# A change to a kernel

A Trainium2 kernel in raw Bass. Each change is traced through the code before it is run; then its result is given, and at the end why.

## The inputs

From the reference program:

~~~python
kernel_name = 'mk_xattn_seq_d1_seqx_r2_9019f8'
~~~

The reference program's inputs, by name, type and shape:

~~~text
x: float32 [8, 1024, 1024]
ctx_2048: float32 [8, 64, 1024]
mask_BxS2_bf1: bool [8, 64]
L0_xattn_Wq: float32 [1024, 1024]
L0_xattn_Wk: float32 [1024, 1024]
L0_xattn_Wv: float32 [1024, 1024]
L0_xattn_Wo: float32 [1024, 1024]
L0_xattn_ln_gamma: float32 [1024]
L0_xattn_ln_beta: float32 [1024]
L0_xattn_gate: float32 [1]
~~~

## The kernel

This version passes the check below. Parts that the changes do not touch are left out, as marked.

~~~python
from contextlib import ExitStack
import concourse.bass as bass
from concourse import mybir
ALU = mybir.AluOpType
ACT = mybir.ActivationFunctionType
AX = mybir.AxisListType
F32 = mybir.dt.float32
F32R = mybir.dt.float32r
U8 = mybir.dt.uint8
P = 128
EPS = 1e-5
HEAD = 64
BIG = 2.0 ** 100
KIB = 1024
def xattn_kernel(nc, x, x_t, ctx_x, mask, wq_b, wk_t, wv_t, wo_t, gamma, beta, gate, out):
    rows, D = x.shape
    B, S = mask.shape
    T = rows // B
    NC = D // P
    CT = B * S // P
    HC = NC // 2
    HD = D // 2
    HT = 512
    assert T == 1024 and D == 1024 and B == 8 and S == 64
    ROUNDS = 2 * B
    STEPS = 14 * ROUNDS
    P1, P5, P6, P3, P7, P2, P4 = range(7)
    QW = 256
    PROBS = 12
    m_scr = nc.dram_tensor("m_scratch", [B, D, D], F32, kind="Internal").ap()
    s_scr = nc.dram_tensor("s_scratch", [rows, D], F32, kind="Internal").ap()
    v_scr = nc.dram_tensor("v_scratch", [2, B * S, D], F32, kind="Internal").ap()
    wo_scr = nc.dram_tensor("wo_split_scratch", [7, P, 2, HC, HD], F32, kind="Internal").ap()
    with ExitStack() as ctx:
# ... lines 35 to 37 left out
        def at(name, kib, shape, dt=F32):
            return nc.alloc_sbuf_tensor_at(name, shape, dt, offset=origin + kib * KIB)
        def sb(name, shape, dt=F32):
            return ctx.enter_context(nc.sbuf_tensor(name, shape, dt))
        def sem(name):
            return ctx.enter_context(nc.semaphore(name))
        def sems(name, n):
            return [sem(f"{name}{i}") for i in range(n)]
# ... lines 46 to 53 stand in the diff
        v_diag = at("v_diag", 120, [P, 2, NC, P], F32R)
        probs = [at("probs0", 200, [P, 9, HT]), at("probs1", 128, [P, 3, HT])]
        wo_quarter = at("wo_quarter", 200, [P, 2, 4, QW])
        wo_sum = at("wo_sum", 208, [P, 4, QW])
        wo_ring = at("wo_ring", 212, [P, 3, 2, QW], F32R)
# ... lines 59 to 65 stand in the diff
        m_stage = [at("m_stage0", 184, [P, B, HD]), at("m_stage1", 152, [P, B, HD]), at("m_stage2", 168, [P, B, HD])]
        ident = sb("ident", [P, P])
        ones_row = sb("ones_row", [P, P], F32R)
        mask_mov = sb("mask_mov", [P, NC, S], F32R)
        mask_off = nc.sbuf_base - NC * S * 4
        mask_f = nc.alloc_sbuf_tensor_at("mask_f", [P, B, S], F32, offset=mask_off)
        mask_u8 = sb("mask_u8", [P, B, S], U8)
        gamma_s = sb("gamma_s", [P, NC])
# ... lines 74 to 83 stand in the diff
        v_scale = sb("v_scale", [P, CT])
        neg_max = sb("neg_max", [P, 2, 8])
        row_sum = sb("row_sum", [P, 2, 8])
        row_rec = sb("row_rec", [P, 2, 8])
        consts_in = sem("consts_in")
        ident_zero = sem("ident_zero")
        ident_made = sem("ident_made")
# ... lines 91 to 102 stand in the diff
        ctx_lo_made = sem("ctx_lo_made")
        w_in = sems("w_in", 16)
        w_hi_made = sem("w_hi_made")
# ... lines 106 to 110 left out
        wo_quarter_in = sems("wo_quarter_in", 2)
# ... lines 112 to 114 left out
        wo_split_stored = sems("wo_split_stored", 3)
# ... lines 116 to 118 left out
        m_stored = sems("m_stored", 3)
        b22_in = sems("b22_in", 4)
        v_done = sem("v_done")
        v_hi_made = sem("v_hi_made")
        v_lo_made = sem("v_lo_made")
        v_stored = sems("v_stored", 2)
        x_in = sems("x_in", 3)
        b_in = sems("b_in", 3)
# ... lines 127 to 132 left out
        mask_made = sem("mask_made")
        item_done = sem("item_done")
        copied = sem("copied")
        added = sem("added")
        q_in = sems("q_in", 4)
        q_stored = sems("q_stored", 4)
        wo_part_in = sems("wo_part_in", 7)
        v_zeroed = sem("v_zeroed")
        v_in = sems("v_in", 4)
        s_in = sems("s_in", PROBS)
# ... lines 143 to 152 left out
        def wait(eng, s, value):
            if value > 0:
                eng.wait_ge(s, value)
# ... lines 156 to 166 left out
        def wait_item_used(eng, w):
            kind, half, c = OPS[w]
            if kind == "M":
                eng.wait_ge(m_done, 4 * (NC * half + c + 1))
            elif c == NC - 1:
                eng.wait_ge(k_done if kind == "K" else v_done, HC * (half + 1))
# ... lines 173 to 176 left out
        def weight_item(w):
            kind, half, c = OPS[w]
            src = {"K": wk_t, "M": wq_b, "V": wv_t}[kind]
# ... lines 180 to 183 left out
        TARGET = {P1: 0, P5: 3, P6: 1, P3: 1, P7: 3, P2: 0, P4: 2}
# ... lines 185 to 203 left out
        def wait_quad(eng, n, half):
# ... lines 205 to 207 left out
            else:
                eng.wait_ge(o_made, NC * (n - ROUNDS) + HC * (half + 1))
        def wait_pair_free(eng, y):
# ... lines 211 to 215 left out
            else:
                eng.wait_ge(a_lo_made, 7 * n + P4 + 1)
        REFILL = (8, 8, 9, 10, 11, 11, 12, 12, 13, 14, 16, 16, 17, 18)
        def wait_b(eng, rnd, slot):
            if rnd > 0:
                eng.wait_ge(b_in[slot], (32 if slot == 2 else 16) * rnd)
            elif slot == 2:
                for i in range(HC):
                    eng.wait_ge(b22_in[i], 16)
            else:
                for i in range(NC * slot, NC * slot + HC):
                    eng.wait_ge(m_stored[i % 3], 32 * (i // 3 + 1))
# ... lines 228 to 237 left out
        def wo_pieces(s):
            return [w for w in range(WO_PIECES) if wo_step(w) == s]
# ... lines 240 to 248 left out
        def quad_rows(ap, n, q):
            base = n % ROUNDS * HT
            rr, nh = q // 2, q % 2
            return ap[base:base + HT, :].rearrange("(g r i) d -> i r g d", g=2, r=2)[:, rr, :, nh * HD:(nh + 1) * HD]
# ... lines 253 to 271 left out
        def _(sp):
            def load_weight(w):
                wait(sp, w_lo_made, w - 15)
# ... lines 275 to 286 left out
            def store_wo_split(w):
                c, h = w // 7 // 2, w // 7 % 2
                sp.wait_ge(wo_lo_made, w + 1)
                sp.dma_start(wo_scr[WO_ORDER[w % 7], :, :, c, h * QW:(h + 1) * QW], wo_ring[:, w % 3].bitcast(F32)
                             ).then_inc(wo_split_stored[w % 3], 16)
            def load_x(y):
                n, half = y // 2, y % 2
                b, blk = n // 2, n % 2
                src = x_t[b * D + half * HD:b * D + (half + 1) * HD, blk * HT:(blk + 1) * HT]
                sp.dma_start(xq[:, y % 3], src.rearrange("(c p) t -> p c t", p=P)).then_inc(x_in[y % 3], 16)
            def load_b(slot, rnd, half, nh):
                src = m_scr[rnd, half * HD:(half + 1) * HD, nh * HD:(nh + 1) * HD]
                sp.dma_start(b_raw[:, slot], src.rearrange("(c p) n -> p c n", p=P)).then_inc(b_in[slot], 16)
            def store_m(i):
                half, c = i // NC, i % NC
                rows_, cols = slice(c * P, (c + 1) * P), slice(half * HD, (half + 1) * HD)
# ... lines 303 to 305 left out
                if half == 0 and c >= HC:
                    sp.dma_start(m_scr[0, rows_, cols], first).then_inc(m_stored[i % 3], 16)
                elif c < HC:
                    sp.dma_start(b_raw[:, half, c, :], first).then_inc(m_stored[i % 3], 16)
                else:
                    sp.dma_start(b_raw[:, 2, c - HC, :], first).then_inc(b22_in[c - HC], 16)
                sp.dma_start(m_scr[1:B, rows_, cols].rearrange("b p n -> p b n"), m_stage[i % 3][:, 1:B]
                             ).then_inc(m_stored[i % 3], 16)
            def store_v(half):
# ... lines 315 to 322 stand in the diff
            sp.dma_start(gate_s[:], gate.partition_broadcast(P)).then_inc(consts_in, 16)
            sp.dma_start(mask_u8[:], mask.partition_broadcast(P)).then_inc(consts_in, 16)
# ... lines 325 to 330 stand in the diff
                if kind == "M":
                    store_m(NC * half + c)
                while ahead < min(t + 16, ITEMS):
                    load_weight(ahead)
                    ahead += 1
                if (kind, half, c) == ("V", 1, 1):
# ... lines 337 to 345 stand in the diff
                    for i in range(3):
                        sp.wait_ge(wo_split_stored[i], 16 * ((WO_PIECES + 2 - i) // 3))
                elif u == 9:
                    sp.wait_ge(b_lo_made, 14 * B)
                elif u >= PROBS:
                    sp.wait_ge(p_transposed, u - PROBS + 1)
                if j == 0:
                    for q in range(4):
                        sp.wait_ge(q_stored[q], 16 * (u // 8 + 1))
                src = s_scr[base:base + HT, j * P:(j + 1) * P].rearrange("(t i) n -> i t n", i=P)
                sp.dma_start(prob(u).rearrange("p (t n) -> p t n", t=4), src).then_inc(s_in[u % PROBS], 16)
            def load_v(b, g):
                for h in range(2):
                    rr = slice(h * HEAD, (h + 1) * HEAD)
                    for part in range(2):
                        src = v_scr[part, b * S:(b + 1) * S, 2 * g * P:(2 * g + 2) * P].rearrange(
                            "s (g e) -> s g e", g=2)[:, :, rr]
                        sp.dma_start(v_diag[rr, part, 2 * g:2 * g + 2, rr].bitcast(F32), src).then_inc(v_in[g], 16)
            def store_quad(n, q):
                sp.dma_start(quad_rows(s_scr if n < ROUNDS else out, n, q), c_out[:, q]).then_inc(q_stored[q], 16)
            def load_quad(n, q):
                sp.wait_ge(q_stored[q], 16 * n)
                sp.dma_start(c_out[:, q], quad_rows(x, n, q)).then_inc(q_in[q], 16)
            def after_product(n, k):
                scores_round = n < ROUNDS
                done = 3 * n if scores_round else 3 * ROUNDS + 7 * (n - ROUNDS) + k + 1
                nxt = n + 1
                if k == P3:
                    sp.wait_ge(added, done + 1 if scores_round else done)
                    store_quad(n, 1)
                if k == P7:
                    sp.wait_ge(added, done + 2 if scores_round else done)
                    store_quad(n, 3)
                    if ROUNDS <= nxt < 2 * ROUNDS:
                        load_quad(nxt, 1)
                if k == P2:
                    sp.wait_ge(added, done + 3 if scores_round else done)
                    store_quad(n, 0)
                    if ROUNDS <= nxt < 2 * ROUNDS:
                        load_quad(nxt, 3)
                if k == P4:
                    if scores_round:
                        sp.wait_ge(copied, 4 * n + 4)
                    else:
                        sp.wait_ge(added, done)
                    store_quad(n, 2)
                if k == P1 and ROUNDS <= n < 2 * ROUNDS:
                    load_quad(n, 2)
            def load_wo_part(k, c):
                if c == 0:
                    sp.wait_ge(item_done, 2 * (14 * (B - 1) + 7 + k + 1))
# ... lines 397 to 400 left out
            def slot(z):
                s, g = z // 2, z % 2
                n, k = s // 7, s % 7
# ... lines 404 to 409 stand in the diff
                        load_x(y)
                    if k == 3 and n < ROUNDS - 1:
                        wait_pair_free(sp, y + 1)
                        load_x(y + 1)
# ... lines 414 to 421 stand in the diff
                            sp.wait_ge(t_made, 8 * rnd + 6)
                            if rnd == 0:
                                for i in range(HC, NC):
                                    sp.wait_ge(m_stored[i % 3], 32 * (i // 3 + 1))
                            load_b(2, rnd, 1, 0)
                        if rnd + 1 < B:
                            if rnd == 0 and q == 9:
                                for i in range(3):
                                    sp.wait_ge(m_stored[i], 32 * 4 + (32 if i == 0 else 16))
# ... lines 431 to 439 left out
                if g == 1 and k == P4 and ROUNDS <= n + 1 < 2 * ROUNDS:
                    load_quad(n + 1, 0)
                if z == 2 * 99:
                    sp.wait_ge(v_zeroed, 1)
                    for i in range(2):
                        sp.wait_ge(v_stored[i], 32)
                    for pair in range(4):
                        load_v(0, pair)
                for u in units(evac_slot, z):
                    m, j = u // 8, u % 8
                    if m % 2 == 1 and j % 2 == 1 and m + 1 < ROUNDS:
# ... lines 451 to 454 left out
                        load_s(u)
            for z in range(2 * STEPS):
                slot(z)
# ... lines 458 to 466 stand in the diff
            pool.wait_ge(ident_zero, 1)
            nc.gpsimd.affine_select(out=ident[:], in_=ident[:], compare_op=ALU.not_equal, fill=1.0, base=0,
                                    pattern=[[-1, P]], channel_multiplier=1).then_inc(ident_made, 1)
            nc.gpsimd.memset(neg_half[:], -0.5).then_inc(ident_zero, 1)
            nc.gpsimd.memset(ones_row[:].bitcast(F32), 0.0).then_inc(rows_zeroed, 1)
            pool.wait_ge(ident_zero, 2)
            for i in range(CT):
                pool.wait_ge(var_added, i + 1)
                nc.gpsimd.tensor_tensor(rstd[:, i:i + 1], var_eps[:, i:i + 1], neg_half[:], ALU.pow
# ... lines 476 to 482 stand in the diff
                nc.gpsimd.tensor_tensor(lo, raw_item(w), hi.bitcast(F32), ALU.subtract).then_inc(w_lo_made, 1)
            def sum_a(n, k):
                if k == P5:
# ... lines 486 to 489 left out
                elif k == P6:
                    pool.wait_ge(sum_made, 4 * n + 1)
                    pool.wait_ge(a_lo_made, 7 * (n - 1) + P7 + 1)
                elif k == P3:
                    pool.wait_ge(sum_made, 4 * n + 2)
                    pool.wait_ge(a_lo_made, 7 * n + P5 + 1)
                else:
                    pool.wait_ge(sum_made, 4 * n + 3)
                    pool.wait_ge(a_lo_made, 7 * n + P6 + 1)
                nc.gpsimd.tensor_tensor(a_sum[:, A_SUM[k]], *sum_operands(n, k)).then_inc(sum_made, 1)
            def normalise(u):
                pr = prob(u).rearrange("p (g s) -> p g s", s=S)
                rec = row_rec[:, u % 2, :].unsqueeze(2).to_broadcast([P, 8, S])
                pool.wait_ge(rec_done, u + 1)
                nc.gpsimd.tensor_tensor(pr, pr, rec, ALU.mult).then_inc(probs_done, 1)
            for s in range(90, STEPS):
                n, k = s // 7, s % 7
                if k == P5 and n >= ROUNDS:
                    sum_a(n, P3)
                if k == P6 and n >= ROUNDS:
# ... lines 510 to 517 left out
                if k == P4 and ROUNDS <= n + 1 < 2 * ROUNDS:
                    sum_a(n + 1, P5)
                    sum_a(n + 1, P6)
        @block.scalar
        def _(act):
            def split_weight_hi(w):
                act.wait_ge(w_in[w % 16], 16 * (w // 16 + 1))
# ... lines 525 to 533 stand in the diff
                    nc.scalar.mul(k_half[half][:, 0, p, :], banks[:, HC * half + p, :], HEAD ** -0.5
                                  ).then_inc(k_hi_made, 1)
            def copy_m(i, p):
                act.wait_ge(m_done, 4 * i + p + 1)
                if p == 0:
                    wait(act, m_stored[i % 3], 32 * (i // 3) - (16 if i == 15 else 0))
                    if i == 15:
                        act.wait_ge(b22_in[0], 16)
                to = m_stage[i % 3][:, :, 2 * p * S:(2 * p + 1) * S]
                nc.scalar.copy(to, banks[:, 2 * (p % 2), :].rearrange("p (b s) -> p b s", s=S)
                               ).then_inc(m_copied_a, 1)
            def copy_v_hi(half, i):
                act.wait_ge(v_done, CT * half + i + 1)
# ... lines 547 to 559 stand in the diff
                    split_weight_hi(3)
            for t in range(ITEMS):
                kind, half, c = OPS[t]
                if t + LEAD < ITEMS:
                    split_weight_hi(t + LEAD)
                if kind == "M":
                    for p in range(4):
                        copy_m(NC * half + c, p)
                elif c == NC - 1 and kind == "K":
                    copy_k_hi(half)
                elif c == NC - 1 and half == 0:
                    for i in range(CT):
                        copy_v_hi(0, i)
            def split_a_hi(s):
# ... lines 574 to 578 left out
                wait(act, item_done, 2 * (s - 1))
                if s == 0:
                    act.wait_ge(m_stored[2], 32 * 4 + 16)
                    act.wait_ge(b22_in[2], 16)
                nc.scalar.copy(a_ring[:, s % 2, 0], a_source(n, k)).then_inc(a_hi_made, 1)
            def split_b_hi(rnd, q):
                k, c = q // 2, 2 * (q % 2)
                if 0 < rnd < B:
                    act.wait_ge(item_done, 2 * (14 * (rnd - 1) + 7 + k + 1))
                elif rnd == 0 and q == 0:
                    act.wait_ge(w_lo_made, 40)
                elif rnd == 0 and q == 2:
                    for w in range(40, 44):
                        wait_item_used(act, w)
# ... lines 593 to 598 stand in the diff
                elif k == P3:
                    wait_b(act, rnd, 2)
                elif k == P2:
                    act.wait_ge(b_in[2], 32 * rnd + 16)
                else:
                    act.wait_ge(t_made, 8 * rnd + 2 * (P5, P6, P7, P4).index(k) + q % 2 + 1)
                nc.scalar.copy(parts[:, k, 0, c:c + 2, :], b_raw[:, B_HOME[k], c:c + 2, :]).then_inc(b_hi_made, 1)
            def round_wo(w):
                if w % 7 == 0:
                    act.wait_ge(wo_quarter_in[w // 7 % 2], 64 * (w // 14 + 1))
                wait(act, wo_summed, wo_sums_by(w))
                wait(act, wo_split_stored[w % 3], 16 * (w // 3))
                nc.scalar.copy(wo_ring[:, w % 3, 0, :], wo_source(w)).then_inc(wo_hi_made, 1)
            def bank_pair(n, k):
                return banks[:, 4:6, :] if k in ON_F else banks[:, 2 * (n % 2):2 * (n % 2) + 2, :]
            def copy_out(n, k):
                if n < ROUNDS and k in FIRST_USE:
                    act.wait_ge(item_done, 2 * (7 * n + k + 1))
                    wait(act, q_stored[TARGET[k]], 16 * n)
                    if n == 0 and k == P1:
                        act.wait_ge(m_stored[0], 32 * 4 + 32)
                        act.wait_ge(b22_in[3], 16)
                    nc.scalar.copy(c_out[:, TARGET[k]], bank_pair(n, k)).then_inc(copied, 1)
            def exponential(u):
                act.wait_ge(max_done, u + 1)
                for g in range(8):
                    cols = slice(g * S, (g + 1) * S)
                    last = nc.scalar.activation(prob(u)[:, cols], prob(u)[:, cols], ACT.Exp,
                                                bias=neg_max[:, u % 2, g:g + 1])
                last.then_inc(exp_done, 1)
            def split_p_hi(u):
# ... lines 630 to 632 left out
                wait(act, o_done, u - 1)
                nc.scalar.copy(p_parts[:, u % 2, 0, :], banks[:, 6, :]).then_inc(p_hi_made, 1)
            def copy_o(u):
                m, j = u // 8, u % 8
                y = 2 * (ROUNDS + m) + j // HC
                act.wait_ge(o_done, u + 1)
                if j % HC == 0:
                    wait_pair_free(act, y)
                nc.scalar.copy(xq[:, y % 3, j % HC, :], banks[:, 7, :]).then_inc(o_made, 1)
# ... lines 642 to 644 left out
            for i in range(CT):
                copy_v_hi(1, i)
            for s in range(STEPS):
                if s + 1 < STEPS:
# ... lines 649 to 653 left out
                for w in wo_pieces(s):
                    round_wo(w)
                for z in (2 * s, 2 * s + 1):
                    for u in units(split_slot, z):
                        split_p_hi(u)
                    for u in units(evac_slot, z):
                        copy_o(u)
                    for u in units(soft_slot, z - EXP):
# ... lines 662 to 683 stand in the diff
                                        ALU.mult, ALU.add).then_inc(a_scaled, 1)
            def split_ctx_lo(c):
                dve.wait_ge(ctx_hi_made, c + 1)
                nc.vector.tensor_tensor(a_parts[:, 1, c, :], a_scaled_t[:, c, :], a_parts[:, 0, c, :].bitcast(F32),
                                        ALU.subtract).then_inc(ctx_lo_made, 1)
            dve.wait_ge(consts_in, 64)
            for c in range(NC):
# ... lines 691 to 693 left out
            for c in range(HC, NC):
                split_ctx_lo(c)
            nc.vector.tensor_scalar(mask_f[:], mask_u8[:], -1.0, BIG, ALU.add, ALU.mult).then_inc(mask_step, 1)
# ... lines 697 to 699 left out
            nc.vector.tensor_scalar(some_key[:], some_key[:], BIG, 1.0 / BIG, ALU.add, ALU.mult).then_inc(mask_step, 1)
# ... lines 701 to 703 left out
            nc.vector.tensor_tensor(key_rec[:], key_rec[:], some_key[:], ALU.mult).then_inc(mask_step, 1)
            dve.wait_ge(mask_step, 5)
            dve.wait_ge(gate_ready, 1)
            by_parity = key_rec[:].rearrange("p (i h) -> p i h", h=2)
            for h in range(2):
# ... lines 709 to 714 stand in the diff
                    nc.vector.scalar_tensor_tensor(out=k_half[half][:, 1, p, :], in0=banks[:, HC * half + p, :],
                                                   scalar=HEAD ** -0.5, in1=k_half[half][:, 0, p, :].bitcast(F32),
                                                   op0=ALU.mult, op1=ALU.subtract).then_inc(k_lo_made, 1)
            def copy_m(i, p):
                dve.wait_ge(m_done, 4 * i + p + 1)
                if p == 0:
                    wait(dve, m_stored[i % 3], 32 * (i // 3) - (16 if i == 15 else 0))
                    if i == 15:
                        dve.wait_ge(b22_in[0], 16)
                to = m_stage[i % 3][:, :, (2 * p + 1) * S:(2 * p + 2) * S]
                nc.vector.tensor_copy(to, banks[:, 2 * (p % 2) + 1, :].rearrange("p (b s) -> p b s", s=S)
# ... lines 726 to 733 stand in the diff
                if kind == "M":
                    for p in range(4):
                        copy_m(NC * half + c, p)
                elif c == NC - 1 and kind == "K":
                    split_k_lo(half)
# ... lines 739 to 748 stand in the diff
                nc.vector.tensor_tensor(a_ring[:, s % 2, 1], a_source(n, k), a_ring[:, s % 2, 0].bitcast(F32),
                                        ALU.subtract).then_inc(a_lo_made, 1)
            def split_b_lo(rnd, q):
                k, c = q // 2, 2 * (q % 2)
                dve.wait_ge(b_hi_made, 14 * rnd + q + 1)
                nc.vector.tensor_tensor(parts[:, k, 1, c:c + 2, :], b_raw[:, B_HOME[k], c:c + 2, :],
                                        parts[:, k, 0, c:c + 2, :].bitcast(F32), ALU.subtract).then_inc(b_lo_made, 1)
            def sum_b(rnd, k, h):
                r0, r1, r2 = (b_raw[:, i, 2 * h:2 * h + 2, :] for i in range(3))
                if k == P5:
                    wait_b(dve, rnd, 1)
                    dve.wait_ge(b_lo_made, 14 * rnd + h + 1)
                    to, one, two = r0, r1, r0
                elif k == P6:
                    wait_b(dve, rnd, 2)
                    dve.wait_ge(b_lo_made, 14 * rnd + 2 + h + 1)
                    to, one, two = r0, r2, r0
                elif k == P7:
                    dve.wait_ge(t_made, 8 * rnd + h + 1)
                    to, one, two = r1, r2, r1
                else:
                    dve.wait_ge(t_made, 8 * rnd + 2 + h + 1)
                    dve.wait_ge(b_lo_made, 14 * rnd + 10 + h + 1)
                    to, one, two = r2, r2, r0
                nc.vector.tensor_tensor(to, one, two, ALU.subtract).then_inc(t_made, 1)
            def sum_wo(w):
# ... lines 775 to 778 left out
                wait(dve, wo_lo_made, w - 6)
                if k == P5:
                    to, one, two = t1, b12, b11
                elif k == P7:
                    to, one, two = t3, b22, b12
                elif k == P6:
# ... lines 785 to 789 left out
                nc.vector.tensor_tensor(to, one, two, ALU.subtract).then_inc(wo_summed, 1)
            def split_wo_lo(w):
                dve.wait_ge(wo_hi_made, w + 1)
                nc.vector.tensor_tensor(wo_ring[:, w % 3, 1, :], wo_source(w), wo_ring[:, w % 3, 0, :].bitcast(F32),
                                        ALU.subtract).then_inc(wo_lo_made, 1)
            def sum_a(n, k):
                if k == P5:
                    wait_quad(dve, n, 0)
# ... lines 798 to 803 stand in the diff
                        dve.wait_ge(a_lo_made, 7 * (n - 1) + P7 + 1)
                elif k == P3:
                    dve.wait_ge(sum_made, 4 * n + 2)
                    dve.wait_ge(a_lo_made, 7 * n + P5 + 1)
                else:
                    dve.wait_ge(sum_made, 4 * n + 3)
                    dve.wait_ge(a_lo_made, 7 * n + P6 + 1)
                nc.vector.tensor_tensor(a_sum[:, A_SUM[k]], *sum_operands(n, k)).then_inc(sum_made, 1)
            def refill(s):
                for rnd, q in refills(s):
                    split_b_lo(rnd, q)
                    if q // 2 in (0, 1, 2, 5):
                        sum_b(rnd, {0: P5, 1: P6, 2: P7, 5: P4}[q // 2], q % 2)
            def bank_pair(n, k):
                return banks[:, 4:6, :] if k in ON_F else banks[:, 2 * (n % 2):2 * (n % 2) + 2, :]
            def add_out(n, k):
                q = TARGET[k]
                if n < ROUNDS and k in FIRST_USE:
                    return
                dve.wait_ge(item_done, 2 * (7 * n + k + 1))
                if n >= ROUNDS:
                    if k in FIRST_USE:
                        dve.wait_ge(q_in[q], 16 * (n - ROUNDS + 1))
                    dve.wait_ge(added, 3 * ROUNDS + 7 * (n - ROUNDS) + k)
# ... lines 828 to 833 stand in the diff
                nc.vector.tensor_reduce(neg_max[:, u % 2, :], prob(u).rearrange("p (g s) -> p g s", s=S),
                                        AX.X, ALU.max, negate=True).then_inc(max_done, 1)
            def sum_rows(u):
                dve.wait_ge(exp_done, u + 1)
                nc.vector.reduce_sum(row_sum[:, u % 2, :], prob(u).rearrange("p (g s) -> p g s", s=S),
                                     AX.X).then_inc(sum_done, 1)
                dve.wait_ge(sum_done, u + 1)
                wait(dve, probs_done, u - 1)
                nc.vector.reciprocal(row_rec[:, u % 2, :], row_sum[:, u % 2, :]).then_inc(rec_done, 1)
            def split_p_lo(u):
# ... lines 844 to 856 stand in the diff
                if s > 0 and n >= ROUNDS:
# ... lines 858 to 863 stand in the diff
                    if k == P5:
                        sum_a(n, P3)
                    if k == P6:
                        sum_a(n, P7)
                    if k == P4 and n + 1 < ROUNDS:
                        sum_a(n + 1, P5)
                    if s > 0:
                        add_out((s - 1) // 7, (s - 1) % 7)
                refill(s)
                for w in wo_pieces(s):
                    split_wo_lo(w)
                for w in wo_pieces(s + 1):
                    if WO_ORDER[w % 7] in (P5, P7, P6, P4):
                        sum_wo(w)
                for z in (2 * s, 2 * s + 1):
                    for u in units(soft_slot, z - SUM):
                        sum_rows(u)
                    for u in units(soft_slot, z - MAX):
                        row_max(u)
                    for u in units(split_slot, z):
# ... lines 884 to 895 stand in the diff
                        t.then_inc(a_transposed, 1)
            def three(to, w_parts, m_parts, first, last, joined=False):
                (wh, wl), (mh, ml) = w_parts, m_parts
                pe.matmul(to, wl, mh, start=first, stop=False, skip_group_check=joined)
                pe.matmul(to, wh, ml, start=False, stop=False, skip_group_check=joined)
                return pe.matmul(to, wh, mh, start=False, stop=last, skip_group_check=joined)
            def k_tile(w, p):
                _, half, c = OPS[w]
                cols = slice(p * P, (p + 1) * P)
                if c == 0:
                    pe.wait_ge(a_scaled, HC * half + p + 1)
                if half == 0 and p == 0:
                    pe.wait_ge(ctx_lo_made, c + 1)
                m = three(banks[:, HC * half + p, :], [w_ring[:, w % 8, t, cols] for t in range(2)],
                          [a_parts[:, t, c, :] for t in range(2)], c == 0, c == NC - 1)
                if c == NC - 1:
                    m.then_inc(k_done, 1)
                elif p == HC - 1:
                    m.then_inc(kv_used, 1)
            def m_pair(w, p):
                _, half, c = OPS[w]
                pair = 4 * (NC * half + c) + p
                if c == 0:
                    pe.wait_ge(k_lo_made, max(HC * half + p + 1, 2 * (p % 2) + 2))
# ... lines 920 to 928 left out
            def v_tile(w, i):
                _, half, c = OPS[w]
                if c == 0:
                    if half == 0:
                        pe.wait_ge(k_lo_made, HC + i + 1)
                    else:
                        pe.wait_ge(v_lo_made, i + 1)
                m = three(banks[:, 4 + i, :], [a_parts[:, t, c, i * P:(i + 1) * P] for t in range(2)],
                          [w_ring[:, w % 8, t, :] for t in range(2)], c == 0, c == NC - 1)
                if c == NC - 1:
                    m.then_inc(v_done, 1)
# ... lines 940 to 956 left out
            def transpose_p(u):
                pe.wait_ge(probs_done, u + 1)
                wait(pe, p_lo_made, u)
                for t in range(4):
                    cols = slice(t * P, (t + 1) * P)
                    m = pe.transpose(banks[:, 6, cols], prob(u)[:, cols], ident[:])
                m.then_inc(p_transposed, 1)
            def values(u):
                m, j = u // 8, u % 8
                pe.wait_ge(p_lo_made, u + 1)
                wait(pe, o_made, u)
                if j % 2 == 0 and m % 2 == 0:
                    pe.wait_ge(v_in[j // 2], 64 * (m // 2 + 1))
                three(banks[:, 7, :], [v_diag[:, t, j, :] for t in range(2)], [p_parts[:, u % 2, t, :] for t in range(2)],
                      True, True).then_inc(o_done, 1)
            def item(s, g):
                n, k = s // 7, s % 7
                rnd = s // 14
                if g == 0:
# ... lines 976 to 978 left out
                    if n == ROUNDS:
                        pe.wait_ge(wo_part_in[k], 64)
                    if s == 0:
# ... lines 982 to 988 stand in the diff
                        if k == P6:
                            pe.wait_ge(copied, 4 * n + 1)
                        if k == P3:
# ... lines 992 to 994 left out
                        if k == P2:
                            pe.wait_ge(added, 3 * n + 1)
                        if k == P4:
                            pe.wait_ge(added, 3 * n + 2)
                        if k == P5:
                            wait(pe, added, 3 * n)
                        if k == P1 and n > 1:
                            pe.wait_ge(copied, 4 * (n - 1))
                    else:
                        before = 3 * ROUNDS + 7 * (n - ROUNDS)
                        if k >= 2:
                            pe.wait_ge(added, before + k - 1)
                        elif k == P5:
                            pe.wait_ge(added, before - 1 if n > ROUNDS else before)
                        else:
                            pe.wait_ge(copied, 4 * ROUNDS if n == ROUNDS + 1 else 4 * (ROUNDS - 1))
                            if n > ROUNDS + 1:
                                pe.wait_ge(added, before - 7)
# ... lines 1013 to 1018 left out
                for c in range(HC):
                    last = three(to, [a_ring[:, s % 2, t, c, g, :] for t in range(2)],
                                 [parts[:, k, t, c, :] for t in range(2)], opens and c == 0, c == HC - 1, True)
                    if c == HC - 1:
                        last.then_inc(item_done, 1)
# ... lines 1024 to 1059 left out
~~~

## The check

Each version is built for the chip and then run in the instruction-level simulator with its race detector on. The run must end, and the outputs must be finite and agree with the reference within bounds. A version can fail by a data race, a semaphore race, a deadlock, NaN or inf, wrong values, a read of memory that it has not written, or a refusal by the build. The simulator fills memory that was never written with NaN and refuses most reads of bytes that still belong to an earlier tile. The race detector takes semaphore waits and drains, with what follows from them, as order. Queue order serves between TensorE's matmuls and transposes, except in the row-tile case below; on another engine it does not order a compute instruction's write after an earlier compute instruction's read, whatever the distance. It also counts as data races, when nothing orders them, two engines on one PSUM bank and 32-partition quadrant, reads included; two matmuls from different row tiles of one tiling mode into one bank and quadrant; and two Pool instructions in which different Q7 cores both read or both write the same 16 partitions, the cores being counted from each operand's start partition. A wait on an engine's compute instruction covers its earlier compute instructions. Most reads of SBUF or PSUM bytes last written under another tensor's name are refused, padding included.

## Change 1, to the kernel above

~~~diff
--- before.py
+++ after.py
@@ -46,8 +46,8 @@
         banks = ctx.enter_context(nc.psum_tensor("banks", [P, 8, 512], F32))
         parts = at("parts", 0, [P, 7, 2, HC, HD], F32R)
         b_raw = at("b_raw", 112, [P, 3, HC, HD])
-        a_sum = at("a_sum", 136, [P, 2, HC, 2, P])
-        xq = at("xq", 144, [P, 3, HC, HT])
+        xq = at("xq", 136, [P, 3, HC, HT])
+        a_sum = at("a_sum", 160, [P, 2, HC, 2, P])
         a_ring = at("a_ring", 168, [P, 2, 2, HC, 2, P], F32R)
         c_out = at("c_out", 184, [P, 4, 2, HD])
         p_parts = at("p_parts", 112, [P, 2, 2, HT], F32R)
@@ -59,7 +59,7 @@
         w_raw = [at("w_raw0", 0, [P, 8, HD]), at("w_raw1", 200, [P, 8, HD])]
         w_ring = at("w_ring", 16, [P, 8, 2, HD], F32R)
         k_half = [at(f"k_half{h}", 48 + 16 * h, [P, 2, HC, B * S], F32R) for h in range(2)]
-        v_out = at("v_out", 48, [P, 2, CT, HD], F32R)
+        v_out = [at("v_out0", 48, [P, 2, CT, HD], F32R), at("v_out1", 96, [P, 2, CT, HD], F32R)]
         a_parts = at("a_parts", 80, [P, 2, NC, B * S], F32R)
         ctx_n = at("ctx_n", 184, [P, CT, D])
         a_scaled_t = at("a_scaled_t", 152, [P, NC, B * S])
@@ -74,10 +74,11 @@
         beta_s = sb("beta_s", [P, NC])
         gate_s = sb("gate_s", [P, 1])
         tanh_gate = sb("tanh_gate", [P, 1])
-        neg_half = sb("neg_half", [P, 1])
         stats = sb("stats", [P, CT, 2, 6])
         mean_var = sb("mean_var", [P, CT, 2])
+        neg_half = sb("neg_half", [P, 1])
         var_eps = sb("var_eps", [P, CT])
+        neg_mean = sb("neg_mean", [P, CT])
         rstd = sb("rstd", [P, CT])
         some_key = sb("some_key", [P, B])
         key_rec = sb("key_rec", [P, B])
@@ -91,12 +92,14 @@
         rows_zeroed = sem("rows_zeroed")
         mask_step = sem("mask_step")
         gate_ready = sem("gate_ready")
-        ctx_in = sems("ctx_in", CT)
+        ctx_in = sems("ctx_in", CT + 1)
         stats_made = sem("stats_made")
         mean_made = sem("mean_made")
         var_added = sem("var_added")
         rstd_made = sem("rstd_made")
+        neg_mean_made = sem("neg_mean_made")
         normed = sem("normed")
+        last_normed = sem("last_normed")
         a_transposed = sem("a_transposed")
         a_scaled = sem("a_scaled")
         ctx_hi_made = sem("ctx_hi_made")
@@ -315,8 +318,10 @@
                 sp.wait_ge(v_lo_made, CT * (half + 1))
                 for part in range(2):
                     sp.dma_start(v_scr[part, :, half * HD:(half + 1) * HD].rearrange("(i p) n -> p i n", p=P),
-                                 v_out[:, part].bitcast(F32)).then_inc(v_stored[half], 16)
-            for i in range(CT):
+                                 v_out[half][:, part].bitcast(F32)).then_inc(v_stored[half], 16)
+            sp.dma_start(ctx_n[:, 0, 0:HD], ctx_x[0:P, 0:HD]).then_inc(ctx_in[CT], 16)
+            sp.dma_start(ctx_n[:, 0, HD:D], ctx_x[0:P, HD:D]).then_inc(ctx_in[0], 16)
+            for i in range(1, CT):
                 sp.dma_start(ctx_n[:, i, :], ctx_x[i * P:(i + 1) * P, :]).then_inc(ctx_in[i], 16)
             sp.dma_start(gamma_s[:], gamma).then_inc(consts_in, 16)
             sp.dma_start(beta_s[:], beta).then_inc(consts_in, 16)
@@ -325,6 +330,7 @@
             for w in range(16):
                 load_weight(w)
             load_x(0)
+            load_x(1)
             ahead = 16
             for t in range(ITEMS):
                 kind, half, c = OPS[t]
@@ -337,9 +343,8 @@
                     store_v(0)
             sp.wait_ge(m_stored[1], 32 * 4 + 16)
             sp.wait_ge(b22_in[1], 16)
-            load_x(1)
+            load_x(2)
             store_v(1)
-            load_x(2)
             def load_s(u):
                 base, j = u // 8 * HT, u % 8
                 if u == 0:
@@ -404,6 +409,8 @@
                 if g == 0 and s > 0:
                     after_product((s - 1) // 7, (s - 1) % 7)
                 if g == 0:
+                    for w in wo_pieces(s - 1):
+                        store_wo_split(w)
                     y = 2 * (n + 1)
                     if k == 0 and 0 < n < ROUNDS - 1:
                         wait_pair_free(sp, y)
@@ -414,8 +421,6 @@
                     for i in range(8):
                         if s == (2 + i if i < 2 else wo_step(7 * (i - 1) - 1) + 1):
                             load_wo_quarter(i)
-                    for w in wo_pieces(s - 1):
-                        store_wo_split(w)
                     for rnd, q in refills(s - 1):
                         if q == 7:
                             sp.wait_ge(b_lo_made, 14 * rnd + 8)
@@ -458,9 +463,12 @@
                 for i in range(28):
                     if 2 * (14 * (B - 1) + 8) + 18 * i // 28 == z:
                         load_wo_part(i // 4, i % 4)
-            after_product(2 * ROUNDS - 1, P4)
-            for s in q_stored:
-                sp.wait_ge(s, 16 * 2 * ROUNDS)
+            for g in range(2):
+                n, q = 2 * ROUNDS - 1, TARGET[P4]
+                sp.wait_ge(added, 3 * ROUNDS + 7 * ROUNDS - 1 + g + 1)
+                sp.dma_start(quad_rows(out, n, q)[:, g], c_out[:, q, g]).then_inc(q_stored[q], 16)
+            for q in range(4):
+                sp.wait_ge(q_stored[q], 16 * (2 * ROUNDS + (1 if q == TARGET[P4] else 0)))
         @block.gpsimd
         def _(pool):
             nc.gpsimd.memset(ident[:], 0.0).then_inc(ident_zero, 1)
@@ -476,7 +484,7 @@
                                         ).then_inc(rstd_made, 1)
             pool.wait_ge(rows_zeroed, 1)
             nc.gpsimd.memset(ones_row[0:1, :].bitcast(F32), 1.0).then_inc(rows_zeroed, 1)
-            pool.wait_ge(normed, CT)
+            pool.wait_ge(last_normed, 2)
             for w in range(ITEMS):
                 hi, lo = w_ring[:, w % 8, 0, :], w_ring[:, w % 8, 1, :]
                 pool.wait_ge(w_hi_made, w + 1)
@@ -525,9 +533,15 @@
                 if w >= 8:
                     wait_item_used(act, w - 8)
                 nc.scalar.copy(w_ring[:, w % 8, 0, :], raw_item(w)).then_inc(w_hi_made, 1)
+            def normalise_context(i):
+                act.wait_ge(neg_mean_made, i + 1)
+                n = D if i < CT - 1 else HD
+                nc.scalar.activation(ctx_n[:, i, 0:n], ctx_n[:, i, 0:n], ACT.Identity, bias=neg_mean[:, i:i + 1],
+                                     scale=rstd[:, i:i + 1]).then_inc(normed if i < CT - 1 else last_normed, 1)
             def split_ctx_hi(c):
-                act.wait_ge(a_scaled, c + 1)
-                nc.scalar.copy(a_parts[:, 0, c, :], a_scaled_t[:, c, :]).then_inc(ctx_hi_made, 1)
+                act.wait_ge(a_transposed, c + 1)
+                nc.scalar.activation(a_parts[:, 0, c, :], banks[:, c, :], ACT.Identity, bias=beta_s[:, c:c + 1],
+                                     scale=gamma_s[:, c:c + 1]).then_inc(ctx_hi_made, 1)
             def copy_k_hi(half):
                 for p in range(HC):
                     act.wait_ge(k_done, HC * half + p + 1)
@@ -547,13 +561,15 @@
                 if i == 0 and half == 0:
                     act.wait_ge(mask_step, 7)
                 if i == 0 and half == 1:
-                    act.wait_ge(v_stored[0], 32)
-                nc.scalar.activation(v_out[:, 0, i, :], banks[:, 4 + i, :], ACT.Copy,
+                    act.wait_ge(v_done, 2 * CT)
+                nc.scalar.activation(v_out[half][:, 0, i, :], banks[:, 4 + i, :], ACT.Copy,
                                      scale=v_scale[:, i:i + 1]).then_inc(v_hi_made, 1)
-            for w in range(3):
-                split_weight_hi(w)
             act.wait_ge(consts_in, 64)
             nc.scalar.activation(tanh_gate[:], gate_s[:], ACT.Tanh).then_inc(gate_ready, 1)
+            for i in range(CT):
+                normalise_context(i)
+                if i > 0:
+                    split_weight_hi(i - 1)
             for c in range(NC):
                 split_ctx_hi(c)
                 if c == 3:
@@ -593,6 +609,8 @@
                 elif rnd == 0 and q == 4:
                     act.wait_ge(v_done, 2 * CT)
                 elif rnd == 0 and q == 6:
+                    act.wait_ge(v_stored[0], 32)
+                elif rnd == 0 and q == 12:
                     act.wait_ge(v_stored[1], 32)
                 if k == P1:
                     wait_b(act, rnd, 0)
@@ -662,22 +680,28 @@
                         exponential(u)
         @block.vector
         def _(dve):
-            def normalise_context(i):
+            def take_stats(i, h):
+                dve.wait_ge(ctx_in[CT if i == 0 and h == 0 else i], 16)
+                nc.vector.bn_stats(stats[:, i, h, :], ctx_n[:, i, h * 512:(h + 1) * 512]).then_inc(stats_made, 1)
+            def take_neg_mean(i):
                 dve.wait_ge(rstd_made, i + 1)
-                nc.vector.tensor_scalar(ctx_n[:, i, :], ctx_n[:, i, :], mean_var[:, i, 0:1], rstd[:, i:i + 1],
-                                        ALU.subtract, ALU.mult).then_inc(normed, 1)
+                nc.vector.scalar_tensor_tensor(out=neg_mean[:, i:i + 1], in0=mean_var[:, i, 0:1], scalar=-1.0,
+                                               in1=rstd[:, i:i + 1], op0=ALU.mult, op1=ALU.mult
+                                               ).then_inc(neg_mean_made, 1)
             for i in range(CT):
-                dve.wait_ge(ctx_in[i], 16)
-                for h in range(2):
-                    nc.vector.bn_stats(stats[:, i, h, :], ctx_n[:, i, h * 512:(h + 1) * 512]).then_inc(stats_made, 1)
+                take_stats(i, 0)
+                take_stats(i, 1)
                 dve.wait_ge(stats_made, 2 * i + 2)
                 nc.vector.bn_aggr(mean_var[:, i, :], stats[:, i, :, :]).then_inc(mean_made, 1)
                 dve.wait_ge(mean_made, i + 1)
                 nc.vector.tensor_scalar(var_eps[:, i:i + 1], mean_var[:, i, 1:2], EPS, None, ALU.add
                                         ).then_inc(var_added, 1)
                 if i > 0:
-                    normalise_context(i - 1)
-            normalise_context(CT - 1)
+                    take_neg_mean(i - 1)
+            take_neg_mean(CT - 1)
+            last = ctx_n[:, CT - 1, HD:D]
+            nc.vector.tensor_scalar(last, last, mean_var[:, CT - 1, 0:1], rstd[:, CT - 1:CT],
+                                    ALU.subtract, ALU.mult).then_inc(last_normed, 1)
             def scale_context(c):
                 dve.wait_ge(a_transposed, c + 1)
                 nc.vector.tensor_scalar(a_scaled_t[:, c, :], banks[:, c, :], gamma_s[:, c:c + 1], beta_s[:, c:c + 1],
@@ -709,6 +733,13 @@
                 rr = slice(h * S, (h + 1) * S)
                 nc.vector.tensor_scalar(v_scale[rr, :], by_parity[rr, :, h], tanh_gate[rr, 0:1], None, ALU.mult
                                         ).then_inc(mask_step, 1)
+            def make_mask(rnd):
+                wait(dve, item_done, 2 * (14 * (rnd - 1) + 8))
+                src = mask_u8[0:1, rnd:rnd + 1, :].to_broadcast([1, NC, S])
+                nc.vector.tensor_scalar(mask_mov[0:1], src, -1.0, BIG, ALU.add, ALU.mult).then_inc(mask_made, 1)
+            nc.vector.memset(mask_mov[:].bitcast(F32), 0.0).then_inc(rows_zeroed, 1)
+            dve.wait_ge(rows_zeroed, 3)
+            make_mask(0)
             def split_k_lo(half):
                 for p in range(HC):
                     dve.wait_ge(k_hi_made, HC * half + p + 1)
@@ -726,8 +757,8 @@
                                       ).then_inc(m_copied_b, 1)
             def split_v_lo(half, i):
                 dve.wait_ge(v_hi_made, CT * half + i + 1)
-                nc.vector.scalar_tensor_tensor(out=v_out[:, 1, i, :], in0=banks[:, 4 + i, :],
-                                               scalar=v_scale[:, i:i + 1], in1=v_out[:, 0, i, :].bitcast(F32),
+                nc.vector.scalar_tensor_tensor(out=v_out[half][:, 1, i, :], in0=banks[:, 4 + i, :],
+                                               scalar=v_scale[:, i:i + 1], in1=v_out[half][:, 0, i, :].bitcast(F32),
                                                op0=ALU.mult, op1=ALU.subtract).then_inc(v_lo_made, 1)
             for t in range(ITEMS):
                 kind, half, c = OPS[t]
@@ -739,10 +770,6 @@
                 elif c == NC - 1 and half == 0:
                     for i in range(CT):
                         split_v_lo(0, i)
-            def make_mask(rnd):
-                wait(dve, item_done, 2 * (14 * (rnd - 1) + 8))
-                src = mask_u8[0:1, rnd:rnd + 1, :].to_broadcast([1, NC, S])
-                nc.vector.tensor_scalar(mask_mov[0:1], src, -1.0, BIG, ALU.add, ALU.mult).then_inc(mask_made, 1)
             def split_a_lo(s):
                 n, k = s // 7, s % 7
                 dve.wait_ge(a_hi_made, s + 1)
@@ -798,6 +825,9 @@
                     wait_quad(dve, n, 1)
                     if n > 0:
                         dve.wait_ge(a_lo_made, 7 * (n - 1) + P3 + 1)
+                    else:
+                        dve.wait_ge(m_stored[1], 32 * 4 + 16)
+                        dve.wait_ge(b22_in[1], 16)
                 elif k == P6:
                     dve.wait_ge(sum_made, 4 * n + 1)
                     if n > 0:
@@ -828,6 +858,14 @@
                 else:
                     dve.wait_ge(copied, 4 * n + {P3: 3, P7: 2, P2: 1}[k])
                 nc.vector.tensor_tensor(c_out[:, q], bank_pair(n, k), c_out[:, q], ALU.add).then_inc(added, 1)
+            def add_last(g):
+                n, q = 2 * ROUNDS - 1, TARGET[P4]
+                dve.wait_ge(item_done, 2 * (STEPS - 1) + g + 1)
+                if g == 0:
+                    dve.wait_ge(q_in[q], 16 * (n - ROUNDS + 1))
+                    dve.wait_ge(added, 3 * ROUNDS + 7 * (n - ROUNDS) + P4)
+                nc.vector.tensor_tensor(c_out[:, q, g], bank_pair(n, P4)[:, g], c_out[:, q, g], ALU.add
+                                        ).then_inc(added, 1)
             def row_max(u):
                 dve.wait_ge(s_in[u % PROBS], 16 * (u // PROBS + 1))
                 wait(dve, exp_done, u - 1)
@@ -844,13 +882,16 @@
                 dve.wait_ge(p_hi_made, u + 1)
                 nc.vector.tensor_tensor(p_parts[:, u % 2, 1, :], banks[:, 6, :], p_parts[:, u % 2, 0, :].bitcast(F32),
                                         ALU.subtract).then_inc(p_lo_made, 1)
-            nc.vector.memset(mask_mov[:].bitcast(F32), 0.0).then_inc(rows_zeroed, 1)
-            dve.wait_ge(rows_zeroed, 3)
-            make_mask(0)
-            refill(-1)
+            for h in range(2):
+                split_b_lo(0, h)
+                sum_b(0, P5, h)
+            for h in range(2):
+                split_b_lo(0, 2 + h)
             split_a_lo(0)
             sum_a(0, P5)
-            for i in range(CT):
+            for h in range(2):
+                sum_b(0, P6, h)
+            for i in range(2):
                 split_v_lo(1, i)
             for s in range(STEPS):
                 n, k = s // 7, s % 7
@@ -858,6 +899,9 @@
                     add_out((s - 1) // 7, (s - 1) % 7)
                 if s + 1 < STEPS:
                     split_a_lo(s + 1)
+                if s == 0:
+                    for i in range(2, CT):
+                        split_v_lo(1, i)
                 if n < ROUNDS:
                     if k == P1:
                         sum_a(n, P6)
@@ -884,12 +928,16 @@
                         split_p_lo(u)
                 if s % 14 == 9 and s // 14 + 1 < B:
                     make_mask(s // 14 + 1)
-            add_out(2 * ROUNDS - 1, P4)
+            for g in range(2):
+                add_last(g)
         @block.tensor
         def _(pe):
             pe.wait_ge(ident_made, 1)
             for i in range(CT):
-                pe.wait_ge(normed, i + 1)
+                if i < CT - 1:
+                    pe.wait_ge(normed, i + 1)
+                else:
+                    pe.wait_ge(last_normed, 2)
                 for c in range(NC):
                     t = pe.transpose(banks[:, c, i * P:(i + 1) * P], ctx_n[:, i, c * P:(c + 1) * P], ident[:])
                     if i == CT - 1:
@@ -982,7 +1030,7 @@
                         pe.wait_ge(m_copied_a, 4 * GROUPS)
                         pe.wait_ge(m_copied_b, 4 * GROUPS)
                     if s == 1:
-                        pe.wait_ge(v_lo_made, 2 * CT)
+                        pe.wait_ge(v_lo_made, CT + 2)
                     if k == P1 and n < ROUNDS:
                         pe.wait_ge(mask_made, rnd + 1)
                     if n < ROUNDS:
~~~

### Trace

1. Hunks in order.
- xq moves to 136 KiB and a_sum to 160 KiB. v_out becomes two tensors, at 48 and 96 KiB.
- neg_half is reordered and neg_mean [P,4] is added. ctx_in grows by one; neg_mean_made and last_normed are new.
- store_v picks v_out[half]. Context tile 0 arrives in two DMAs. load_x(1) moves early, and load_x(2) goes before store_v(1).
- store_wo_split moves forward in slot. The last P4 quad is stored in two pieces.
- Pool waits last_normed 2.
- ACT gains normalise_context. split_ctx_hi now reads banks[:, c, :] and waits a_transposed. copy_v_hi waits v_done. split_b_hi waits v_stored[0] at q 6 and v_stored[1] at q 12.
- DVE gains take_stats, take_neg_mean, a half-tile normalise, an earlier make_mask(0), an m_stored/b22_in wait in sum_a, add_last, and a reordered prologue.
- PE waits last_normed for the last tile, and v_lo_made CT + 2 at s == 1.

2. Layout. xq is 3·4·512·4 = 24 KiB, at 136..160, with slots at 136, 144 and 152. a_sum fills 160..168. m_stage1 and a_scaled_t both fill 152..168. load_x(0) and load_x(1) use 136..152, which none of the printed setup tensors touch. load_x(2) reaches 152..160 and follows `sp.wait_ge(m_stored[1], 32 * 4 + 16)` and b22_in[1]. Is a_sum guarded? The new `else` branch of P5 in DVE's sum_a holds the same two waits. Stage-1 stores are i = 1, 4, 7, 10, 13; the last gives one m_stored increment and b22_in[1], so 144 is the full count.

3. v_out1 is 16 KiB at 96..112, over a_parts part 1. Can ACT write it while PE still reads a_parts? `act.wait_ge(v_done, 2 * CT)` at i == 0 needs all eight V completions. parts[:, 3] (48..64) is refilled from q 6, after v_stored[0]; parts[:, 6] (96..112) from q 12, after v_stored[1]. The buffers are guarded.

4. Space: the highest `at` end is 218 KiB = 223232 bytes. Small tensors: 3584 for ident, ones_row, mask_mov and mask_u8, and about 620 for the rest with neg_mean, so 227436 against 229376. Padding to 32 bytes adds about 148. It fits, if the origin adds nothing; its lines are left out.

5. Context statistics. take_stats(0,0) waits ctx_in[4], take_stats(0,1) ctx_in[0], and tile 1 waits ctx_in[1]; each has one DMA of 16. take_neg_mean forms -mean·rstd after rstd_made. ACT waits neg_mean_made i+1, which also covers rstd and, through DVE's stats_made wait 2i+2, the reads of ctx_n. For i = 3 ACT takes columns 0..511 and DVE takes 512..1023; both increment last_normed, so 2 needs both. Scale and bias as [P,1] operands are legal for ACTIVATE.

6. mask_mov and rows_zeroed. mask_f aliases mask_mov. The memset now follows `dve.wait_ge(mask_step, 5)`. The lines that read mask_f are left out, so only that wait is seen. Could DVE's increment satisfy Pool's `wait_ge(rows_zeroed, 1)` first? DVE has already waited rstd_made 4, and those Pool instructions follow the ones_row memset, so Pool's first increment precedes DVE's. DVE's wait for 3 needs all three increments. No ambiguity there.

7. split_ctx_hi. Before, it waited `a_scaled, c + 1` and read SBUF a_scaled_t. Now:
`act.wait_ge(a_transposed, c + 1)` then `nc.scalar.activation(a_parts[:, 0, c, :], banks[:, c, :], ...)`.
DVE's scale_context has `dve.wait_ge(a_transposed, c + 1)` then a tensor_scalar reading `banks[:, c, :]`. For c = 0, PE's last-tile transpose raises a_transposed to 1, and both engines may then read bank 0 on all four quadrants. What orders the two reads?

8. The candidates are a_scaled and ctx_hi_made. ACT no longer waits a_scaled. DVE waits ctx_hi_made c+1 in split_ctx_lo, which needs a_scaled_t[c], so it runs after scale_context(c). Lines 691 to 693 are left out, but they are unchanged, and the earlier ACT waited a_scaled c+1 before producing ctx_hi_made c+1. A DVE wait for ctx_hi_made c+1 ahead of scale_context(c) would have deadlocked the passing version. So nothing hidden there orders DVE's read of bank c after ACT's. In the other direction ACT has only a_transposed, neg_mean_made and w_in/consts_in behind it, none issued after scale_context(0). The two reads of bank 0 are unordered. The Trainium skill's page "PSUM — Partial Sum Buffer" states that ScalarE-read with VectorE-read on one bank and quadrant raises PSUM_COLLISION, so both being reads does not excuse it.

9. The same edit opens a second gap. k_tile with half 0, p = 1, c = 0 waits a_scaled 2 and, from the preceding p = 0 tile in program order, ctx_lo_made 1. That covers ctx_hi_made 1, not ACT's read of bank 1. PE then writes bank 1 while split_ctx_hi(1) may still be reading transposed data. For p = 3, bank 3 is in the same state. This is a write against an unordered read.

10. Prologue of the main loop. v_lo(1,0..1) read banks 4 and 5; PE at s == 1 waits v_lo_made 6. v_lo(1,2..3) read banks 6 and 7, which transposes and values use only much later. SP blocks in store_v(1) on v_lo_made 8, which needs split_a_lo(1), hence sum_a(0, P5), hence m_stored[1], b22_in[1] and x_in[1], all issued earlier. No cycle in the printed lines. refills(-1) is left out; the replacement names q 0..3, and whether that matches cannot be read here.

11. Tail. add_last(0) waits item_done 2·223 + 1 = 447, add_last(1) waits 448. The bases are added counts 48 + 112 - 1 + g + 1 = 160 and 161, matching SP's waits. The two stores bring q_stored[2] to 16·33. Whether item_done's g = 0 half covers just bank 4+0 or 2+0 depends on left-out output lines, though a_ring[..., g, :] suggests it.

12. Weighing: the bank overlap in step 7 holds for each of eight banks without any ordering edge and is met during setup, before anything else suspected. Step 9 adds a PE write against an ACT read. The forecast is a data race, reported as a PSUM conflict between ScalarE and VectorE on bank c.

Verdict before the run: it fails with a data race (chance of passing: 4 in 100).

### Result

The version failed with a data race.

~~~text
PsumBankConflict: PSUM bank conflict (core 0): Activation READ(banks) and the earlier DVE READ(banks) both use PSUM bank 0, partitions 0-31, and nothing orders them: the earlier instruction is DVE instruction #22 and engine Activation is only synchronized with DVE instructions through #21.
Prior Instruction I-5607 : DVE TensorScalarPtr wait:S[a_transposed]>=1 out=[dt.float32@a_scaled_t_71_set:[[4096, 128], [1, 512]]] in=[dt.float32@banks_set:[[4096, 128], [1, 512]], dt.float32@gamma_s_set:[[8, 128], [1, 1]], dt.float32@beta_s_set:[[8, 128], [1, 1]]] op0=AluOpType.mult reverse0=False op1=AluOpType.add reverse1=False apply_transpose=False is_tensor_scalar_addr=False is_scalar_tensor_tensor=False is_tensor_tensor_scan=False negate_second_output=False  update:S[a_scaled]++1
Current Instruction I-2042 : ACT Activation wait:S[a_transposed]>=1 out=[dt.float32r@a_parts_69_set:[[8192, 128], [1, 512]]] in=[dt.float32@banks_set:[[4096, 128], [1, 512]], dt.float32@beta_s_set:[[8, 128], [1, 1]], dt.float32@gamma_s_set:[[8, 128], [1, 1]], 0] func=ActivationFunctionType.Identity  update:S[ctx_hi_made]++1
~~~

## Trying a fix

Steps 7 and 8 found it: Activation's split_ctx_hi(0) and DVE #22, scale_context(0), both read bank 0 after a_transposed 1. DVE must wait ctx_hi_made c + 1; a_scaled then also covers ACT's read, closing step 9's gap while ACT still starts straight from a_transposed.

~~~diff
--- before.py
+++ after.py
@@ -705,4 +705,5 @@
             def scale_context(c):
                 dve.wait_ge(a_transposed, c + 1)
+                dve.wait_ge(ctx_hi_made, c + 1)
                 nc.vector.tensor_scalar(a_scaled_t[:, c, :], banks[:, c, :], gamma_s[:, c:c + 1], beta_s[:, c:c + 1],
                                         ALU.mult, ALU.add).then_inc(a_scaled, 1)
~~~

ACT reads bank c, then DVE, and k_tile's a_scaled wait puts PE's write after both. No cycle appears: split_ctx_hi waits a_transposed, and split_weight_hi(3) between them needs only w_in[3], never a_scaled. No buffer or semaphore is added. The remaining risk is a second fault behind the first, above all in the reordered DVE prologue beside the left-out refills(-1). The guards for v_out1 and a_sum look complete, so passing is likely. Chance of passing: 84 in 100.

The patched version failed with a data race.

~~~text
RaceCondition: Single-core race (core 0)
READ(a_scaled_t_71) without proper synchronization with prior op WRITE(a_scaled_t_71) which is DVE instruction #22, but this READ is only synchronized with DVE instructions through #21.
Prior Instruction I-5608 : DVE TensorScalarPtr wait:S[ctx_hi_made]>=1 out=[dt.float32@a_scaled_t_71_set:[[4096, 128], [1, 512]]] in=[dt.float32@banks_set:[[4096, 128], [1, 512]], dt.float32@gamma_s_set:[[8, 128], [1, 1]], dt.float32@beta_s_set:[[8, 128], [1, 1]]] op0=AluOpType.mult reverse0=False op1=AluOpType.add reverse1=False apply_transpose=False is_tensor_scalar_addr=False is_scalar_tensor_tensor=False is_tensor_tensor_scan=False negate_second_output=False  update:S[a_scaled]++1
[cut]
~~~

### A second try, on top of the first

The PSUM conflict is gone, but the first patch fell short: another fault of the same edit shows. The message, cut before the reader, names DVE #22 as the prior write, scale_context(0) into a_scaled_t. The printed DVE reader is split_ctx_lo(0), which subtracts a_parts from a_scaled_t[:, 0] after waiting only ctx_hi_made 1. In the kernel that passed, split_ctx_hi waited a_scaled c + 1, so ctx_hi_made c + 1 carried DVE's write round through Activation. Change 1 replaced that wait with a_transposed c + 1 and the link broke; ctx_hi_made now even precedes the write. Queue order on DVE does not supply completion. A repair can put a wait for a_scaled c + 1 before the read. Placed in split_ctx_lo, it serves all eight c and leaves Activation's early start alone.

~~~diff
--- before.py
+++ after.py
@@ -710,4 +710,5 @@
             def split_ctx_lo(c):
                 dve.wait_ge(ctx_hi_made, c + 1)
+                dve.wait_ge(a_scaled, c + 1)
                 nc.vector.tensor_tensor(a_parts[:, 1, c, :], a_scaled_t[:, c, :], a_parts[:, 0, c, :].bitcast(F32),
                                         ALU.subtract).then_inc(ctx_lo_made, 1)
~~~

With a_scaled c + 1 waited, each read of a_scaled_t follows its completed write, while ctx_hi_made still covers a_parts. The scale must already precede the split in DVE's queue for the passing version to have run, so no deadlock is added. Later reuse of a_scaled_t's bytes is ordered through ctx_lo_made. What remains is a further hidden fault in the reordered prologue, the moved buffers or the split tail; their printed guards look complete. Chance of passing: 86 in 100.

The patched version passed the check.

The run confirms that both waits together clear the check; it was not run on a chip. They cure the fault: ACT, then DVE, reads bank c, and DVE's split follows its own completed write. The patch gives up the two engines' overlap on one bank, which had to go. `dve.wait_ge(a_transposed, c + 1)` is now redundant, since ACT waited for that count before ctx_hi_made.

## Why change 1 failed

Two rules decide. By the check's rules, two engines on one PSUM bank and quadrant need an order between them, even if both only read. Before the change, `act.wait_ge(a_scaled, c + 1)` supplied it, and ACT read only SBUF.

The second rule is that a DVE read of bytes an earlier DVE instruction wrote needs a wait or a drain that covers the write. Without the a_scaled wait, ctx_hi_made says nothing of a_scaled_t, so split_ctx_lo had only queue order behind it. This was already so before either patch. The first conflict stopped the run before it could show.

A chip would be exposed to the first fault too. The Trainium skill's page "PSUM — Partial Sum Buffer" measured ScalarE-read against VectorE-read on one bank and quadrant raising PSUM_COLLISION in 20 of 20 executes with overlapping streams, and colliding readers mostly got wrong data. Its page "VectorE: DVE Perf Modes" reports stale columns when a DVE instruction reads what the previous one wrote with no semaphore between, and that one DVE instruction in between removed them. Which instructions stand between scale_context(c) and split_ctx_lo(c) rests on left-out lines 691 to 693, so whether a chip would show the second fault cannot be read here. This kernel's overlap on a chip was not run.

The trace in hindsight. The forecast was right, and steps 7 and 8 decided it. The trace missed the second fault: step 8 followed ctx_hi_made into split_ctx_lo but did not ask what completes DVE's write of a_scaled_t once ACT no longer waits for it.

Recounts agree: 227436 bytes before padding, 144 for stage 1, item_done 447 and 448, added 160 and 161.

Step 9's fault, PE writing bank 1 beside ACT's read, was not reported, since the checker stopped earlier. The patched version lacks it: DVE's scale follows ACT's read, so k_tile's a_scaled wait covers both readers.

The pass settles for the checker the doubts resting on left-out lines: the origin in step 4, mask_f's readers in step 6, refills(-1) in step 10 and the g halves in step 11. Step 8 also touched left-out lines, but closed them by a deadlock argument.

To carry over. When an engine's source moves from an SBUF copy to the PSUM bank that the copy was made from, check that some wait, on either side, orders it against the other engine's read of that bank, that the later matmul into the bank waits for the new reader, and that no third instruction relied on the dropped wait to see the copy's write completed.
